# A change to a kernel

A Trainium2 kernel in raw Bass. Each change is traced through the code before it is run; then its result is given, and at the end why.

## The inputs

The reference program's inputs, by name, type and shape:

~~~text
L0_attn_x: float32 [2, 1024, 128]
L0_attn_norm_w: float32 [128]
L0_attn_Wq: float32 [128, 128]
L0_attn_Wk: float32 [128, 128]
L0_attn_Wv: float32 [128, 128]
L0_attn_Wqf: float32 [8, 16]
L0_attn_Wkf: float32 [8, 16]
L0_attn_Wout: float32 [256, 128]
L0_ffn_Wgate: float32 [128, 8]
L0_ffn_bgate: float32 [8]
L0_ffn_W1: float32 [8, 128, 256]
L0_ffn_b1: float32 [8, 256]
L0_ffn_W2: float32 [8, 128, 256]
L0_ffn_b2: float32 [8, 256]
L0_ffn_Wg: float32 [8, 256, 256]
L0_ffn_bg: float32 [8, 256]
L0_ffn_Wl: float32 [8, 256, 256]
L0_ffn_bl: float32 [8, 256]
L0_ffn_W3: float32 [8, 256, 128]
L0_ffn_b3: float32 [8, 128]
~~~

## The kernel

This version passes the check below. Parts that the changes do not touch are left out, as marked.

~~~python
from contextlib import ExitStack
import numpy as np
import concourse.bass as bass
from concourse import mybir
ALU = mybir.AluOpType
ACT = mybir.ActivationFunctionType
AX = mybir.AxisListType
F32 = mybir.dt.float32
BF16 = mybir.dt.bfloat16
B, T, D = 2, 1024, 128
H, HD = 16, 8
WINDOW = 64
CH = 128
NC = B * T // CH
GC = 4
NG = NC // GC
GT = GC * CH
UNITS = 4
UD = HD + 1
NF = UD * (UD + 1) // 2
FS = 48
PR = 2 * FS
NP = H // 2
SLOTS = [(0, 2), (1, 1), (2, 0), (0, 1), (1, 0), (0, 0)]
RUNS = [(0, 0, 0, 3), (3, 0, 1, 2), (5, 0, 2, 1)]
KP = HD * len(SLOTS)
ROW_VALID, ROW_ONE = KP + WINDOW, KP + WINDOW + 1
KR = KP + WINDOW + 2
BIG = -1.0e30
E, F = 8, 256
TOPK = 2
N = B * T
REGION = N + CH
ROW = D + 2 * E
NT = TOPK * N // CH + E
RESULTS = TOPK * N
EPS_LN, EPS_RMS, EPS_LIN = 1e-5, 1e-6, 1e-6
def constants():
# ... lines 39 to 41 left out
    sums = np.zeros((KR, 2, PR), np.float32)
# ... lines 43 to 56 left out
    keep = np.ones((128, NC + 1), np.float32)
# ... lines 58 to 70 left out
    c["iota8"] = np.tile(np.arange(E, dtype=np.float32), (128, 1))
    c["region0"] = np.tile(np.arange(E, dtype=np.float32) * REGION, (128, 1))
# ... lines 73 to 76 left out
    c["tiles"] = np.arange(NT, dtype=np.float32)[None]
# ... lines 78 to 85 left out
def build(nc, ins, con, out):
    with ExitStack() as ctx:
        sb = lambda n, s, d=F32: ctx.enter_context(nc.sbuf_tensor(n, s, d))
        sem = lambda n: ctx.enter_context(nc.semaphore(n))
        dram = lambda n, s, d=F32: nc.dram_tensor(n, s, d).ap()
        qa_parts = dram("qa_parts", (3, HD, 2, H, N), BF16)
# ... lines 92 to 94 left out
        ident = sb("ident", [128, 128])
        identb = sb("identb", [128, 128], BF16)
        sums = sb("sums", [KR, 2, PR], BF16)
        blockdiag = sb("blockdiag", [D, D])
        statemask = sb("statemask", [PR, 4 * UD])
        keep = sb("keep", [128, NC + 1])
        norm_w = sb("norm_w", [D, 1])
        wq = sb("wq", [D, D])
        wqT = sb("wqT", [D, D])
        wkv = sb("wkv", [D, 2, D])
        wout = sb("wout", [D, 2, D])
        wfeat = sb("wfeat", [16, 2, D])
        mblk = sb("mblk", [D, D])
        wa = sb("wa", [D, D])
        minus_half = sb("minus_half", [128, NC])
        x_all = sb("x_all", [CH, NC, D])
        stats = sb("stats", [CH, NC, 6])
        mv = sb("mv", [CH, NC, 2])
        vareps = sb("vareps", [CH, 2, NC])
        rstd = sb("rstd", [CH, NC])
        rboth = sb("rboth", [CH, NC])
        xscale = sb("xscale", [CH, NC])
        xbias = sb("xbias", [CH, NC])
        h_tok = sb("h_tok", [CH, GC, D])
        hT = sb("hT", [D, WINDOW + N])
        kv_tok = sb("kv_tok", [CH, NC, 3, D])
        rest = sb("rest", [D, 3, GT])
        w12_ = sb("w12", [D, E * 2 * F])
        wgl_ = sb("wgl", [128, E * 2 * 2 * F])
        qa = wgl_[:, 0:3 * N].bitcast(BF16).rearrange("p (a s t) -> p a s t", a=2, s=3)
# ... lines 125 to 128 left out
        u_tok = sb("u_tok", [CH, H, UD])
        usum = sb("usum", [CH, H])
        ut = sb("ut", [CH, H, UD])
        phik = sb("phik", [CH, 2, H, FS])
        v1 = sb("v1", [CH, 2, 2, H, 32])
        state = sb("state", [PR, H, 32])
# ... lines 135 to 151 left out
        wgate = sb("wgate", [D, E])
        bgate = sb("bgate", [128, E])
        iota8 = sb("iota8", [128, E])
        tokid = sb("tokid", [CH, NC])
        before = sb("before", [128, 128], BF16)
        ones = sb("ones", [128, 128], BF16)
        count = sb("count", [128, E])
        region0 = sb("region0", [128, E])
# ... lines 160 to 175 left out
        padrows = sb("padrows", [CH, ROW])
        tiles = sb("tiles", [1, NT])
# ... lines 178 to 185 left out
        w12 = w12_[:].rearrange("p (e f) -> p e f", e=E)
        wgl = wgl_[:].rearrange("p (e k f) -> p e k f", e=E, k=2)
        b12 = sb("b12", [128, E, 2 * F])
        b3 = sb("b3", [128, E, D])
# ... lines 190 to 205 left out
        res = [ks_[:].rearrange("p a w h t -> p (a w h t)").bitcast(F32)[:, 2048 * k:2048 * (k + 1)].rearrange("p (c d) -> p c d", c=NC) for k in range(2)]
        ps = ctx.enter_context(nc.psum_tensor("ps", [128, 8, 512], F32))
        SQ, ST, A, OUT0, OUT1, PHI, KV, TR = range(8)
        w_in, c_in, s_in = sem("w_in"), sem("c_in"), sem("s_in")
        x_in = [sem(f"x_in{g}") for g in range(NG)]
        zeroed = sem("zeroed")
        wstep, wstep_c = sem("wstep"), sem("wstep_c")
        mv_ready, ve_ready, pow_ready, rb_ready, h_ready = (sem(n) for n in ("mv_ready", "ve_ready", "pow_ready", "rb_ready", "h_ready"))
        hps_ready, hT_ready = sem("hps_ready"), sem("hT_ready")
        proj_ready, part0, rest1, part1, part2 = (sem(n) for n in ("proj_ready", "part0", "rest1", "part1", "part2"))
        kv_proj, kv_copied = sem("kv_proj"), sem("kv_copied")
        parts_out = [sem(f"parts_out{g}") for g in range(NG)]
        stack_in = [sem("stack_in0"), sem("stack_in1")]
        sq_ready, max_done, nh_done, mneg_ready = sem("sq_ready"), sem("max_done"), sem("nh_done"), sem("mneg_ready")
# ... lines 220 to 222 left out
        st_ready, exp_done, out_ready, evac_done = sem("st_ready"), sem("exp_done"), sem("out_ready"), sem("evac_done")
        t_lin, t_win, t_cat, cat_copied, wout_ready = (sem(n) for n in ("t_lin", "t_win", "t_cat", "cat_copied", "wout_ready"))
        z1, z2, norm_lin, norm_win = sem("z1"), sem("z2"), sem("norm_lin"), sem("norm_win")
        xaffine, xh_ready, x1_ready, st2_done, mv2_ready, ve2_ready, rstd2_ready, h2_ready = (
            sem(n) for n in ("xaffine", "xh_ready", "x1_ready", "st2_done", "mv2_ready", "ve2_ready", "rstd2_ready", "h2_ready"))
# ... lines 228 to 236 left out
        e_in, b_in = sem("e_in"), sem("b_in")
# ... lines 238 to 244 left out
        def settle(engine):
            engine.wait_ge(settled, 1)
        def computed(engine, value):
            if not isinstance(value, int):
                value = engine.snap(engine.to_reg(value))
            settle(engine)
            return value
# ... lines 252 to 254 left out
            def run(j, k, i, known, at):
                for d in places:
                    if at + d not in known and (not isinstance(j, int) or 0 <= j + d < NT):
                        known[at + d] = engine.value_load(table[0:1, 0, bass.ds(j + d, 1)], min_val=0, max_val=E - 1)
                step(j, k, turns(i, k), lambda d: known[at + d])
# ... lines 260 to 267 left out
            for j in range(NT - 4, NT + 2):
                run(j, j % 4, j // 4, known, j)
        x_dram = ins["x"].rearrange("b (c p) d -> p (b c) d", p=CH)
        N_W, N_C = 9, 16
        WRITES = 9
        STACKS = 16 * 3 * len(RUNS)
        split = lambda n: ins[n].rearrange("(a e) f -> a e f", a=1).to_broadcast([128, E, ins[n].shape[1]])
        def part_of(g, t, part):
            if t == 1:
                return kp[:, part, bass.ds(g * GT + WINDOW, GT)]
            return qa[:, t // 2, part, bass.ds(g * GT, GT)]
        def pad_regions(engine, experts):
            engine.wait_ge(tail_ready, 1)
            for e in experts:
                row = engine.value_load(tail_i[0:1, e:e + 1], min_val=0, max_val=E * REGION - CH)
                engine.dma_start(routed[bass.ds(row, CH), :], padrows[:]).then_inc(padded, 16)
        block = ctx.enter_context(nc.Block())
        @block.sync
        def _(sp):
            for g in range(NG):
                sp.dma_start(x_all[:, g * GC:(g + 1) * GC], x_dram[:, g * GC:(g + 1) * GC]).then_inc(x_in[g], 16)
            sp.wait_ge(w_in, 16 * N_W)
            for dst, name in ((identb, "identb"), (sums, "sums"), (statemask, "statemask"), (keep, "keep"), (iota8, "iota8"),
                              (region0, "region0"), (tokid, "tokid"), (before, "before"), (ones, "ones"), (padrows, "padrows"),
                              (tiles, "tiles"), (count, "region0")):
                sp.dma_start(dst[:].rearrange("r a f -> r (a f)") if name == "sums" else dst[:], con[name]).then_inc(c_in, 16)
            sp.dma_start(wout[:, 0, :], ins["Wout"][0:D, :]).then_inc(c_in, 16)
            sp.dma_start(wout[:, 1, :], ins["Wout"][D:2 * D, :]).then_inc(c_in, 16)
            sp.dma_start(wgate[:], ins["Wgate"]).then_inc(c_in, 16)
            sp.dma_start(bgate[:], ins["bgate"].rearrange("(a e) -> a e", a=1).to_broadcast([128, E])).then_inc(c_in, 16)
            for p in range(2):
                sp.dma_start(qs[KP:KR, p], con["qrows"]).then_inc(s_in, 16)
                sp.dma_start(as_[KP:KR, p], con["arows"]).then_inc(s_in, 16)
                for w in range(2):
                    sp.dma_start(ks[KP:KR, p, w], con["krows"]).then_inc(s_in, 16)
            sp.dma_start(b12[:, :, 0:F], split("b1")).then_inc(b_in, 16)
            sp.dma_start(b12[:, :, F:], split("b2")).then_inc(b_in, 16)
            sp.dma_start(b3[:], split("b3")).then_inc(b_in, 16)
            def write_parts(g):
                sp.wait_ge(part2, 3 * (g + 1))
                for p in range(3):
                    for t in range(2):
                        sp.dma_start(qa_parts[p, :, t, :, g * GT:(g + 1) * GT].rearrange("d h t -> h d t"),
                                     qa[:, t, p, g * GT:(g + 1) * GT]).then_inc(parts_out[g], 16)
                    lo = WINDOW + g * GT if g else 0
                    sp.dma_start(k_parts[2 - p, :, :, lo:WINDOW + (g + 1) * GT].rearrange("d h t -> h d t"),
                                 kp[:, p, lo:WINDOW + (g + 1) * GT]).then_inc(parts_out[g], 16)
            def load_stack(c, p, i):
                if not isinstance(c, int) or c >= 2:
                    sp.wait_ge(out_ready, UNITS * (2 * i + p - 1))
                for s, qp, kpp, n in RUNS:
                    rows = slice(HD * s, HD * (s + n))
                    sp.dma_start(qas[rows, p].rearrange("r a h t -> r (a h) t"),
                                 qa_parts[qp:qp + n, :, :, :, bass.ds(c * CH, CH)].rearrange("s d a h t -> (s d) (a h) t")).then_inc(stack_in[p], 16)
                    for w in range(2):
                        sp.dma_start(ks[rows, p, w],
                                     k_parts[kpp:kpp + n, :, :, bass.ds(c * CH + w * WINDOW, CH)].rearrange("s d h t -> (s d) h t")).then_inc(stack_in[p], 16)
                if p == 0:
                    sp.dma_start(ks[ROW_VALID:ROW_VALID + 1, p, 0], con["valid"][bass.ds(c, 1)]).then_inc(stack_in[p], 16)
            write_parts(0)
            sp.wait_ge(parts_out[0], 16 * WRITES)
            sp.wait_ge(s_in, 16 * 8)
            load_stack(0, 0, 0)
            load_stack(1, 1, 0)
            for g in range(1, NG):
                write_parts(g)
            for g in range(1, NG):
                sp.wait_ge(parts_out[g], 16 * WRITES)
            for c in range(2, 4):
                load_stack(c, c % 2, c // 2)
            with sp.Fori(2, NC // 2) as i:
                for p in range(2):
                    load_stack(i * 2 + p, p, i)
            sp.wait_ge(phik_ready, NC)
            sp.dma_start(bgl[:, :, 0:F], split("bg")).then_inc(b_in, 16)
            sp.dma_start(bgl[:, :, F:], split("bl")).then_inc(b_in, 16)
            for k in range(2):
                sp.dma_start(w3[:, :, k, :], ins["W3"][:, k * 128:(k + 1) * 128, :].rearrange("e d f -> d e f")).then_inc(b_in, 16)
            sp.dma_start(routed[E * REGION:E * REGION + CH, :], padrows[:]).then_inc(padded, 16)
            pad_regions(sp, range(0, E // 2))
            sp.wait_ge(table_ready, 1)
# ... lines 349 to 364 left out
            for g in range(NG):
                for k in range(2):
                    lo = k * N + g * GT
                    sp.dma_start(res[k][:, g * GC:(g + 1) * GC], results[lo:lo + GT, :].rearrange("(c p) d -> p c d", p=CH)).then_inc(res_in[g], 16)
            for g in range(NG):
                sp.wait_ge(out_sum, g + 1)
                sp.dma_start(out.rearrange("b (c p) d -> p (b c) d", p=CH)[:, g * GC:(g + 1) * GC], x_all[:, g * GC:(g + 1) * GC]).then_inc(done, 16)
            sp.wait_ge(done, 16 * NG)
        @block.tensor
        def _(pe):
            mm = nc.tensor.matmul
            pe.wait_ge(w_in, 16 * N_W)
            mm(ps[:, TR, 0:D], wfeat[:, 0, :], wfeat[:, 1, :], start=True, stop=True).then_inc(wstep, 1)
            pe.wait_ge(wstep_c, 1)
            mm(ps[:, A, 0:D], wqT[:], mblk[:], start=True, stop=True).then_inc(wstep, 1)
            def transposes(g):
                pe.wait_ge(h_ready, g + 1)
                if not isinstance(g, int) or g:
                    pe.wait_ge(hT_ready, g)
                for cc in range(GC):
                    t = nc.tensor.transpose(ps[:, TR, cc * CH:(cc + 1) * CH], h_tok[:, cc, :], ident[:])
                t.then_inc(hps_ready, 1)
            def group(g, last):
                pe.wait_ge(hT_ready, g + 1)
                pe.wait_ge(wstep_c, 2)
                for t, w in enumerate((wq[:], wkv[:, 0, :], wa[:])):
                    if not isinstance(g, int) or g:
                        pe.wait_ge(rest1, 3 * (g - 1) + t + 1)
                    mm(ps[:, SQ + t, :], w, hT[:, bass.ds(g * GT + WINDOW, GT)], start=True, stop=True).then_inc(proj_ready, 1)
                if not last:
                    transposes(g + 1)
                for cc in range(GC):
                    bank, lo = OUT0 + cc % 2, g * GT + cc * CH
                    if not isinstance(g, int) or g or cc > 1:
                        pe.wait_ge(kv_copied, GC * g + cc - 1)
                    mm(ps[:, bank, 0:2 * D], hT[:, lo + WINDOW:lo + WINDOW + CH], wkv[:].rearrange("p a d -> p (a d)"),
                       start=True, stop=True)
                    mm(ps[:, bank, 2 * D:3 * D], hT[:, lo:lo + CH], wkv[:, 1, :],
                       start=True, stop=True).then_inc(kv_proj, 1)
            transposes(0)
            for g in range(NG):
                group(g, g == NG - 1)
            pe.wait_ge(kv_copied, NC)
            pe.wait_ge(rest1, 3 * NG)
            pe.wait_ge(c_in, 16 * N_C)
            def post(c, u, p):
                static = isinstance(c, int)
                has = [not static or 0 <= c - k < NC for k in range(4)]
                if u == 0 and has[1]:
                    pe.wait_ge(evac_done, UNITS * c)
                    if not static or c > 1:
                        pe.wait_ge(x1_ready, c - 1)
# ... lines 417 to 598 left out
        @block.scalar
        def _(act):
            a_ = nc.scalar.activation
            for dst, src in ((wfeat[:, 0, :], ins["WqfT"]), (wfeat[:, 1, :], ins["WkfT"]), (blockdiag[:], con["blockdiag"]), (wqT[:], ins["WqT"]),
                             (ident[:], con["ident"]), (norm_w[:], ins["norm_w"].rearrange("(d a) -> d a", a=1)), (wq[:], ins["Wq"]),
                             (wkv[:, 0, :], ins["Wk"]), (wkv[:, 1, :], ins["Wv"])):
                act.dma_start(dst, src).then_inc(w_in, 16)
            act.wait_ge(w_in, 16 * N_W)
            act.wait_ge(wstep, 2)
            nc.scalar.mul(wa[:], ps[:, A, 0:D], 0.5).then_inc(wstep_c, 1)
            def normed(g):
                act.wait_ge(hps_ready, g + 1)
                a_(hT[:, bass.ds(g * GT + WINDOW, GT)], ps[:, TR, :], ACT.Copy, scale=norm_w[:, 0:1]).then_inc(hT_ready, 1)
            def group(g, last):
                for t in range(3):
                    act.wait_ge(proj_ready, 3 * g + t + 1)
                    a_(part_of(g, t, 0), ps[:, SQ + t, :], ACT.Copy, scale=float(HD) ** -0.5 if t == 0 else 1.0).then_inc(part0, 1)
                for t in range(3):
                    act.wait_ge(rest1, 3 * g + t + 1)
                    nc.scalar.copy(part_of(g, t, 1), rest[:, t, :]).then_inc(part1, 1)
                if not last:
                    normed(g + 1)
                for cc in range(GC):
                    act.wait_ge(kv_proj, g * GC + cc + 1)
                    nc.scalar.copy(kv_tok[:, bass.ds(g * GC + cc, 1)].rearrange("p a w d -> p (a w d)"),
                                   ps[:, OUT0 + cc % 2, 0:3 * D]).then_inc(kv_copied, 1)
            normed(0)
            group(0, False)
            with act.Fori(1, NG - 1) as g:
                group(g, False)
            group(NG - 1, True)
            def post(c, u):
                static = isinstance(c, int)
                has = [not static or 0 <= c - k < NC for k in range(4)]
                if u == 0 and has[3]:
                    act.wait_ge(r_gap, c - 2)
                    a_(egap[:], gap[:], ACT.Exp).then_inc(r_egap, 1)
                if u == 1 and has[1]:
                    if not static or c > 1:
                        act.wait_ge(x1_ready, c - 1)
                    a_(xh[:], x_all[:, bass.ds(c - 1, 1), :].rearrange("p a d -> p (a d)"), ACT.Identity,
                       scale=xscale[:, bass.ds(c - 1, 1)], bias=xbias[:, bass.ds(c - 1, 1)]).then_inc(xh_ready, 1)
                if u == 2 and (has[1] or has[2]):
                    lo, hi = (0 if has[1] else 2), (3 if has[2] else 2)
                    act.wait_ge(t_cat, c)
                    nc.scalar.copy(catT[:, lo:hi].rearrange("p k t -> p (k t)"), ps[:, TR, lo * CH:hi * CH]).then_inc(cat_copied, 1)
# ... lines 645 to 651 left out
            def chunk(c, p):
                for u in range(UNITS):
                    n = c * UNITS + u
                    early = isinstance(n, int)
                    j, hf = u // 2, u % 2
                    bank = OUT0 + u % 2
                    if not (early and c == 0):
                        post(c, u)
                    act.wait_ge(st_ready, n + 1)
                    a_(pmat[:, u % 2].rearrange("p g t -> p (g t)"), ps[:, ST, :], ACT.Exp).then_inc(exp_done, 1)
                    if not early or c < NC - 1 or u < 3:
                        squares(n + 1, (u + 1) % 4)
                    act.wait_ge(out_ready, n + 1)
                    if u == 0 and (not early or n > 4):
                        act.wait_ge(t_win, c - 1)
                    nc.scalar.copy(linT[:, p, u, :], ps[:, bank, 0:CH])
                    nc.scalar.copy(winT[:, p, 2 * hf:2 * hf + 2, j * WINDOW:(j + 1) * WINDOW],
                                   ps[:, bank, CH:2 * CH].rearrange("p (s t) -> p s t", s=2)).then_inc(evac_done, 1)
            act.wait_ge(xaffine, 1)
            squares(0, 0)
            weights = [(w12[:, :, 0:F], ins["W1"]), (w12[:, :, F:], ins["W2"])] + [
                (wgl[:, :, k, lo:lo + F], ins[n][:, k * 128:(k + 1) * 128, :]) for k in range(2) for lo, n in ((0, "Wg"), (F, "Wl"))]
            def weights_in(some):
                for dst, src in some:
                    act.dma_start(dst, src.rearrange("e d f -> d e f")).then_inc(e_in, 16)
            for c in range(4):
                chunk(c, c % 2)
                if c == 0:
                    for g in range(NG):
                        act.wait_ge(parts_out[g], 16 * WRITES)
                weights_in(weights[c:c + 1])
            with act.Fori(2, NC // 2 - 1) as i:
                for p in range(2):
                    chunk(i * 2 + p, p)
            for c in range(NC - 2, NC):
                chunk(c, c % 2)
                weights_in(weights[4 + c - (NC - 2):][:1])
            for c in range(NC, NC + 3):
                for u in range(UNITS):
                    post(c, u)
# ... lines 692 to 721 left out
        def _(dve):
            v = nc.vector
            v.memset(hT[:, 0:WINDOW], 0.0).then_inc(settled, 1)
            for c in range(NC):
                if c % GC == 0:
                    dve.wait_ge(x_in[c // GC], 16)
                v.bn_stats(stats[:, c, :], x_all[:, c, :]).then_inc(mv_ready, 1)
            for c in range(NC):
                if c % GC == 0:
                    dve.wait_ge(mv_ready, NC)
                v.bn_aggr(mv[:, c, :], stats[:, c, :]).then_inc(mv_ready, 1)
            dve.wait_ge(mv_ready, 2 * NC)
            var = mv[:, :, 1]
            v.tensor_scalar(vareps[:, 0, :], var, EPS_LN, None, ALU.add).then_inc(ve_ready, 1)
            dve.wait_ge(pow_ready, 1)
            v.tensor_tensor(rboth[:], rstd[:], rstd[:], ALU.mult).then_inc(rb_ready, 1)
            v.scalar_tensor_tensor(out=xbias[:], in0=mv[:, :, 0], scalar=-1.0, in1=rstd[:], op0=ALU.mult, op1=ALU.mult)
            v.tensor_scalar(xscale[:], rstd[:], 1.0, None, ALU.add).then_inc(xaffine, 1)
            dve.wait_ge(rb_ready, 1)
            v.tensor_tensor(rboth[:], rboth[:], var, ALU.mult).then_inc(rb_ready, 1)
            dve.wait_ge(rb_ready, 2)
            v.tensor_scalar(vareps[:, 1, :], rboth[:], EPS_RMS, None, ALU.add).then_inc(ve_ready, 1)
            dve.wait_ge(w_in, 16 * N_W)
            dve.wait_ge(wstep, 1)
            v.tensor_tensor(mblk[:], ps[:, TR, 0:D], blockdiag[:], ALU.mult).then_inc(wstep_c, 1)
            dve.wait_ge(pow_ready, 2)
            v.tensor_tensor(rboth[:], vareps[:, 1, :], rstd[:], ALU.mult).then_inc(rb_ready, 1)
            dve.wait_ge(rb_ready, 3)
            def key_features(c, p):
                static = isinstance(c, int)
                if not static or c > 1:
                    dve.wait_ge(out_ready, UNITS * (c - 1))
                    dve.wait_ge(phik_ready, c)
                if not static or c:
                    dve.wait_ge(cross_ready, c)
                if static and c < 2:
                    dve.wait_ge(kv_copied, NC if c else GC)
                v.tensor_copy(v1[:, p, 1, :, 0:HD], kv_tok[:, bass.ds(c, 1), 1, :].rearrange("p a (h d) -> p (a h) d", h=H))
                v.tensor_copy(v1[:, p, 0, :, 0:HD], kv_tok[:, bass.ds(c, 1), 2, :].rearrange("p a (h d) -> p (a h) d", h=H))
                v.tensor_copy(u_tok[:, :, 1:UD], kv_tok[:, bass.ds(c, 1), 0, :].rearrange("p a (h d) -> p (a h) d", h=H)).then_inc(us, 1)
                dve.wait_ge(us, c * 2 + 1)
                v.tensor_reduce(usum[:], u_tok[:], AX.X, ALU.add).then_inc(us, 1)
                dve.wait_ge(us, c * 2 + 2)
                v.scalar_tensor_tensor(out=ut[:], in0=u_tok[:], scalar=2.0, in1=usum[:].to_broadcast([CH, H, UD]),
                                       op0=ALU.mult, op1=ALU.subtract).then_inc(ut_done, 1)
                dve.wait_ge(ut_done, c + 1)
                v.tensor_tensor(phik[:, p, :, 0:UD], ut[:], u_tok[:], ALU.mult).then_inc(phik_ready, 1)
            def rows(g):
                if not isinstance(g, int) or g:
                    dve.wait_ge(hps_ready, g)
                for cc in range(GC):
                    at = bass.ds(g * GC + cc, 1)
                    t = v.tensor_scalar(h_tok[:, cc, :], x_all[:, at, :].rearrange("p a d -> p (a d)"),
                                        mv[:, at, 0:1].rearrange("p a d -> p (a d)"), rboth[:, at], ALU.subtract, ALU.mult)
                t.then_inc(h_ready, 1)
            def group(g, last):
                if not last:
                    rows(g + 1)
                for t in range(3):
                    dve.wait_ge(part0, 3 * g + t + 1)
                    if t == 0 and (not isinstance(g, int) or g):
                        dve.wait_ge(part2, 3 * g)
                    v.scalar_tensor_tensor(out=rest[:, t, :], in0=ps[:, SQ + t, :], scalar=float(HD) ** -0.5 if t == 0 else 1.0,
                                           in1=part_of(g, t, 0), op0=ALU.mult, op1=ALU.subtract).then_inc(rest1, 1)
                for t in range(3):
                    dve.wait_ge(part1, 3 * g + t + 1)
                    v.tensor_tensor(part_of(g, t, 2), rest[:, t, :], part_of(g, t, 1), ALU.subtract).then_inc(part2, 1)
            rows(0)
            dve.wait_ge(zeroed, 7)
            group(0, False)
            key_features(0, 0)
            with dve.Fori(1, NG - 1) as g:
                group(g, False)
            group(NG - 1, True)
            dve.wait_ge(c_in, 16 * N_C)
            def post(c, u, p, i):
                static = isinstance(c, int)
                has = [not static or 0 <= c - k < NC for k in range(4)]
                tr = ps[:, TR, :].rearrange("p (h f) -> p h f", f=32)
                z3 = zrec[:].rearrange("p (h a) -> p h a", a=1)
                if u == 0:
                    n = c - 2
                    if has[3]:
                        dve.wait_ge(r_egap, n)
                        v.tensor_scalar(wsum[:], egap[:], 1.0, None, ALU.add).then_inc(r_ws, 1)
                    if has[1]:
                        dve.wait_ge(t_lin, c)
                        v.tensor_scalar(z3, tr[:, :, HD:UD], EPS_LIN, None, ALU.add).then_inc(z1, 1)
                    if has[3]:
                        dve.wait_ge(r_ws, n)
# ... lines 812 to 1025 left out
            for g in range(NG):
                at = slice(g * GC, (g + 1) * GC)
                dve.wait_ge(res_in[g], 32)
                v.tensor_tensor(res[0][:, at], res[0][:, at], res[1][:, at], ALU.add).then_inc(res_sum, 1)
                dve.wait_ge(res_sum, g + 1)
                v.tensor_tensor(x_all[:, at], x_all[:, at], res[0][:, at], ALU.add).then_inc(out_sum, 1)
        @block.gpsimd
        def _(pool):
            q = nc.gpsimd
            q.memset(minus_half[:], -0.5).then_inc(zeroed, 1)
            q.memset(v1[:], 0.0).then_inc(zeroed, 1)
            q.memset(kp[:, :, 0:WINDOW], 0.0).then_inc(zeroed, 1)
            q.memset(state[:], 0.0).then_inc(zeroed, 1)
            q.memset(phik[:], 0.0).then_inc(zeroed, 1)
            q.memset(u_tok[:, :, 0:1], 1.0).then_inc(zeroed, 1)
            pool.wait_ge(zeroed, 6)
            q.memset(v1[:, :, :, :, HD:HD + 1], 1.0).then_inc(zeroed, 1)
            for k in range(2):
                pool.wait_ge(ve_ready, k + 1)
                q.tensor_tensor(rstd[:] if k == 0 else vareps[:, 1, :], vareps[:, k, :], minus_half[:], ALU.pow).then_inc(pow_ready, 1)
            def cross_products(c, p, part):
                if part == 0:
                    pool.wait_ge(us, computed(pool, c * 2 + 1))
                at = UD
                for dl in range(1, UD):
# ... lines 1051 to 1058 left out
            def post(c, u, p, i):
                static = isinstance(c, int)
                has = [not static or 0 <= c - k < NC for k in range(4)]
                if u == 1 and has[3]:
                    if not static or c > 4:
                        pool.wait_ge(scattered[1 - p], computed(pool, 32 * (i - 2 + p)))
                    pool.wait_ge(h2_ready, computed(pool, c - 2))
                    q.tensor_copy(routed_row[:, 1 - p, 0:D], h2[:, 1 - p, :]).then_inc(staged, 1)
                if u == 3 and has[1]:
                    pool.wait_ge(ve2_ready, computed(pool, c))
                    q.tensor_tensor(rstd2[:], ve2[:], minus_half[:, 0:1], ALU.pow).then_inc(rstd2_ready, 1)
                if u == 3 and has[3]:
                    pool.wait_ge(r_slot, computed(pool, c - 2))
                    pool.wait_ge(r_row, computed(pool, c - 2))
                    pool.wait_ge(staged, computed(pool, c - 2))
                    scatter(1 - p, 0)
                    if static and c == NC + 2:
                        scatter(1 - p, 1)
                if u == 0 and (not static or 0 <= c - 4 < NC - 1):
                    scatter(p, 1)
            def chunk(c, p, i):
                first = isinstance(c, int) and c == 0
                for u in range(UNITS):
                    n = c * UNITS + u
                    pool.wait_ge(square_done, computed(pool, n + 1))
                    q.affine_select(out=amat[:, u % 2], in_=amat[:, u % 2], compare_op=ALU.is_ge, fill=0.0, base=0,
                                    pattern=[[0, 4], [1, CH]], channel_multiplier=-1).then_inc(amask_ready, 1)
                    if u >= 2 and not (isinstance(c, int) and c == NC - 1):
                        cross_products(c + 1, 1 - p, u - 2)
                    if not first:
                        post(c, u, p, i)
# ... lines 1090 to 1108 left out
_NAMES = {"x": "L0_attn_x", "norm_w": "L0_attn_norm_w", "Wq": "L0_attn_Wq", "Wk": "L0_attn_Wk", "Wv": "L0_attn_Wv", "Wout": "L0_attn_Wout",
          **{n: "L0_ffn_" + n for n in ("Wgate", "bgate", "W1", "b1", "W2", "b2", "Wg", "bg", "Wl", "bl", "W3", "b3")}}
def kernel(**inputs):
# ... lines 1112 to 1115 left out
    arrays["WqfT"] = np.ascontiguousarray(np.tile(np.transpose(inputs["L0_attn_Wqf"]), (1, H)))
    arrays["WkfT"] = np.ascontiguousarray(np.tile(np.transpose(inputs["L0_attn_Wkf"]), (1, H)))
    con = constants()
    nc = _bacc.Bacc("TRN2", target_bir_lowering=False, num_devices=1)
    feed, ins, cin = {}, {}, {}
    for group, aps, pre in ((arrays, ins, "in_"), (con, cin, "const_")):
        for k, a in group.items():
            feed[pre + k] = a
            aps[k] = nc.dram_tensor(pre + k, a.shape, mybir.dt.from_np(a.dtype), kind="ExternalInput").ap()
    out = nc.dram_tensor("out", (B, T, D), F32, kind="ExternalOutput").ap()
# ... lines 1126 to 1129 left out
~~~

## The check

Each version is built for the chip and then run in the instruction-level simulator with its race detector on. The run must end, and the outputs must be finite and agree with the reference within bounds. A version can fail by a data race, a semaphore race, a deadlock, NaN or inf, wrong values, a read of memory that it has not written, or a refusal by the build. The simulator fills memory that was never written with NaN and refuses most reads of bytes that still belong to an earlier tile.

## Change 1, to the kernel above

~~~diff
--- before.py
+++ after.py
@@ -206,14 +206,14 @@
         res = [ks_[:].rearrange("p a w h t -> p (a w h t)").bitcast(F32)[:, 2048 * k:2048 * (k + 1)].rearrange("p (c d) -> p c d", c=NC) for k in range(2)]
         ps = ctx.enter_context(nc.psum_tensor("ps", [128, 8, 512], F32))
         SQ, ST, A, OUT0, OUT1, PHI, KV, TR = range(8)
-        w_in, c_in, s_in = sem("w_in"), sem("c_in"), sem("s_in")
+        i_in, w_in, f_in, c_in, r_in, s_in = (sem(n) for n in ("i_in", "w_in", "f_in", "c_in", "r_in", "s_in"))
         x_in = [sem(f"x_in{g}") for g in range(NG)]
         zeroed = sem("zeroed")
         wstep, wstep_c = sem("wstep"), sem("wstep_c")
         mv_ready, ve_ready, pow_ready, rb_ready, h_ready = (sem(n) for n in ("mv_ready", "ve_ready", "pow_ready", "rb_ready", "h_ready"))
         hps_ready, hT_ready = sem("hps_ready"), sem("hT_ready")
         proj_ready, part0, rest1, part1, part2 = (sem(n) for n in ("proj_ready", "part0", "rest1", "part1", "part2"))
-        kv_proj, kv_copied = sem("kv_proj"), sem("kv_copied")
+        kv_proj, kv_even, kv_odd = sem("kv_proj"), sem("kv_even"), sem("kv_odd")
         parts_out = [sem(f"parts_out{g}") for g in range(NG)]
         stack_in = [sem("stack_in0"), sem("stack_in1")]
         sq_ready, max_done, nh_done, mneg_ready = sem("sq_ready"), sem("max_done"), sem("nh_done"), sem("mneg_ready")
@@ -268,8 +268,8 @@
             for j in range(NT - 4, NT + 2):
                 run(j, j % 4, j // 4, known, j)
         x_dram = ins["x"].rearrange("b (c p) d -> p (b c) d", p=CH)
-        N_W, N_C = 9, 16
-        WRITES = 9
+        N_W, N_F, N_C, N_R = 3, 4, 4, 12
+        WRITES = 6
         STACKS = 16 * 3 * len(RUNS)
         split = lambda n: ins[n].rearrange("(a e) f -> a e f", a=1).to_broadcast([128, E, ins[n].shape[1]])
         def part_of(g, t, part):
@@ -286,35 +286,35 @@
         def _(sp):
             for g in range(NG):
                 sp.dma_start(x_all[:, g * GC:(g + 1) * GC], x_dram[:, g * GC:(g + 1) * GC]).then_inc(x_in[g], 16)
-            sp.wait_ge(w_in, 16 * N_W)
-            for dst, name in ((identb, "identb"), (sums, "sums"), (statemask, "statemask"), (keep, "keep"), (iota8, "iota8"),
-                              (region0, "region0"), (tokid, "tokid"), (before, "before"), (ones, "ones"), (padrows, "padrows"),
-                              (tiles, "tiles"), (count, "region0")):
-                sp.dma_start(dst[:].rearrange("r a f -> r (a f)") if name == "sums" else dst[:], con[name]).then_inc(c_in, 16)
-            sp.dma_start(wout[:, 0, :], ins["Wout"][0:D, :]).then_inc(c_in, 16)
-            sp.dma_start(wout[:, 1, :], ins["Wout"][D:2 * D, :]).then_inc(c_in, 16)
-            sp.dma_start(wgate[:], ins["Wgate"]).then_inc(c_in, 16)
-            sp.dma_start(bgate[:], ins["bgate"].rearrange("(a e) -> a e", a=1).to_broadcast([128, E])).then_inc(c_in, 16)
+            for dst, src in ((wfeat[:, 0, :], ins["WqfT"]), (wfeat[:, 1, :], ins["WkfT"]), (blockdiag[:], con["blockdiag"]), (wqT[:], ins["WqT"])):
+                sp.dma_start(dst, src).then_inc(f_in, 16)
             for p in range(2):
                 sp.dma_start(qs[KP:KR, p], con["qrows"]).then_inc(s_in, 16)
                 sp.dma_start(as_[KP:KR, p], con["arows"]).then_inc(s_in, 16)
                 for w in range(2):
                     sp.dma_start(ks[KP:KR, p, w], con["krows"]).then_inc(s_in, 16)
-            sp.dma_start(b12[:, :, 0:F], split("b1")).then_inc(b_in, 16)
-            sp.dma_start(b12[:, :, F:], split("b2")).then_inc(b_in, 16)
-            sp.dma_start(b3[:], split("b3")).then_inc(b_in, 16)
+            for dst, name in ((identb, "identb"), (sums, "sums"), (statemask, "statemask"), (keep, "keep")):
+                sp.dma_start(dst[:].rearrange("r a f -> r (a f)") if name == "sums" else dst[:], con[name]).then_inc(c_in, 16)
+            def router_in():
+                for dst, name in ((iota8, "iota8"), (region0, "region0"), (tokid, "tokid"), (before, "before"), (ones, "ones"),
+                                  (padrows, "padrows"), (tiles, "tiles"), (count, "region0")):
+                    sp.dma_start(dst[:], con[name]).then_inc(r_in, 16)
+                sp.dma_start(wout[:, 0, :], ins["Wout"][0:D, :]).then_inc(r_in, 16)
+                sp.dma_start(wout[:, 1, :], ins["Wout"][D:2 * D, :]).then_inc(r_in, 16)
+                sp.dma_start(wgate[:], ins["Wgate"]).then_inc(r_in, 16)
+                sp.dma_start(bgate[:], ins["bgate"].rearrange("(a e) -> a e", a=1).to_broadcast([128, E])).then_inc(r_in, 16)
             def write_parts(g):
                 sp.wait_ge(part2, 3 * (g + 1))
                 for p in range(3):
-                    for t in range(2):
-                        sp.dma_start(qa_parts[p, :, t, :, g * GT:(g + 1) * GT].rearrange("d h t -> h d t"),
-                                     qa[:, t, p, g * GT:(g + 1) * GT]).then_inc(parts_out[g], 16)
+                    sp.dma_start(qa_parts[p, :, :, :, g * GT:(g + 1) * GT].rearrange("d a h t -> h d a t"),
+                                 qa[:, :, p, g * GT:(g + 1) * GT]).then_inc(parts_out[g], 16)
                     lo = WINDOW + g * GT if g else 0
                     sp.dma_start(k_parts[2 - p, :, :, lo:WINDOW + (g + 1) * GT].rearrange("d h t -> h d t"),
                                  kp[:, p, lo:WINDOW + (g + 1) * GT]).then_inc(parts_out[g], 16)
-            def load_stack(c, p, i):
-                if not isinstance(c, int) or c >= 2:
-                    sp.wait_ge(out_ready, UNITS * (2 * i + p - 1))
+            def load_stack(c):
+                p = c % 2
+                if c >= 2:
+                    sp.wait_ge(out_ready, UNITS * (c - 1))
                 for s, qp, kpp, n in RUNS:
                     rows = slice(HD * s, HD * (s + n))
                     sp.dma_start(qas[rows, p].rearrange("r a h t -> r (a h) t"),
@@ -327,17 +327,22 @@
             write_parts(0)
             sp.wait_ge(parts_out[0], 16 * WRITES)
             sp.wait_ge(s_in, 16 * 8)
-            load_stack(0, 0, 0)
-            load_stack(1, 1, 0)
-            for g in range(1, NG):
+            load_stack(0)
+            write_parts(1)
+            load_stack(1)
+            router_in()
+            for g in range(2, NG):
                 write_parts(g)
             for g in range(1, NG):
                 sp.wait_ge(parts_out[g], 16 * WRITES)
-            for c in range(2, 4):
-                load_stack(c, c % 2, c // 2)
-            with sp.Fori(2, NC // 2) as i:
-                for p in range(2):
-                    load_stack(i * 2 + p, p, i)
+            pieces = [(w12[:, :, 0:F], ins["W1"].rearrange("e d f -> d e f"), e_in), (w12[:, :, F:], ins["W2"].rearrange("e d f -> d e f"), e_in)] + [
+                (wgl[:, :, k, lo:lo + F], ins[n][:, k * 128:(k + 1) * 128, :].rearrange("e d f -> d e f"), e_in)
+                for k in range(2) for lo, n in ((0, "Wg"), (F, "Wl"))] + [
+                (b12[:, :, 0:F], split("b1"), b_in), (b12[:, :, F:], split("b2"), b_in), (b3[:], split("b3"), b_in)]
+            for c in range(2, NC):
+                load_stack(c)
+                for dst, src, got in pieces[c - 3:c - 2] if c >= 3 else ():
+                    sp.dma_start(dst, src).then_inc(got, 16)
             sp.wait_ge(phik_ready, NC)
             sp.dma_start(bgl[:, :, 0:F], split("bg")).then_inc(b_in, 16)
             sp.dma_start(bgl[:, :, F:], split("bl")).then_inc(b_in, 16)
@@ -373,10 +378,11 @@
         @block.tensor
         def _(pe):
             mm = nc.tensor.matmul
-            pe.wait_ge(w_in, 16 * N_W)
-            mm(ps[:, TR, 0:D], wfeat[:, 0, :], wfeat[:, 1, :], start=True, stop=True).then_inc(wstep, 1)
-            pe.wait_ge(wstep_c, 1)
-            mm(ps[:, A, 0:D], wqT[:], mblk[:], start=True, stop=True).then_inc(wstep, 1)
+            def weights_folded():
+                pe.wait_ge(f_in, 16 * N_F)
+                mm(ps[:, KV, 0:D], wfeat[:, 0, :], wfeat[:, 1, :], start=True, stop=True).then_inc(wstep, 1)
+                pe.wait_ge(wstep_c, 1)
+                mm(ps[:, PHI, 0:D], wqT[:], mblk[:], start=True, stop=True).then_inc(wstep, 1)
             def transposes(g):
                 pe.wait_ge(h_ready, g + 1)
                 if not isinstance(g, int) or g:
@@ -386,29 +392,37 @@
                 t.then_inc(hps_ready, 1)
             def group(g, last):
                 pe.wait_ge(hT_ready, g + 1)
-                pe.wait_ge(wstep_c, 2)
+                if not g:
+                    pe.wait_ge(w_in, 16 * N_W)
                 for t, w in enumerate((wq[:], wkv[:, 0, :], wa[:])):
                     if not isinstance(g, int) or g:
                         pe.wait_ge(rest1, 3 * (g - 1) + t + 1)
+                    if not g and t == 2:
+                        weights_folded()
+                        pe.wait_ge(wstep_c, 2)
                     mm(ps[:, SQ + t, :], w, hT[:, bass.ds(g * GT + WINDOW, GT)], start=True, stop=True).then_inc(proj_ready, 1)
                 if not last:
                     transposes(g + 1)
                 for cc in range(GC):
                     bank, lo = OUT0 + cc % 2, g * GT + cc * CH
                     if not isinstance(g, int) or g or cc > 1:
-                        pe.wait_ge(kv_copied, GC * g + cc - 1)
+                        pe.wait_ge((kv_even, kv_odd)[cc % 2], (GC * g + cc) // 2)
                     mm(ps[:, bank, 0:2 * D], hT[:, lo + WINDOW:lo + WINDOW + CH], wkv[:].rearrange("p a d -> p (a d)"),
                        start=True, stop=True)
                     mm(ps[:, bank, 2 * D:3 * D], hT[:, lo:lo + CH], wkv[:, 1, :],
                        start=True, stop=True).then_inc(kv_proj, 1)
+            pe.wait_ge(i_in, 16)
             transposes(0)
             for g in range(NG):
                 group(g, g == NG - 1)
-            pe.wait_ge(kv_copied, NC)
+            pe.wait_ge(kv_even, NC // 2)
+            pe.wait_ge(kv_odd, NC // 2)
             pe.wait_ge(rest1, 3 * NG)
             pe.wait_ge(c_in, 16 * N_C)
             def post(c, u, p):
                 static = isinstance(c, int)
+                if static and c == 1 and u == 0:
+                    pe.wait_ge(r_in, 16 * N_R)
                 has = [not static or 0 <= c - k < NC for k in range(4)]
                 if u == 0 and has[1]:
                     pe.wait_ge(evac_done, UNITS * c)
@@ -599,18 +613,19 @@
         @block.scalar
         def _(act):
             a_ = nc.scalar.activation
-            for dst, src in ((wfeat[:, 0, :], ins["WqfT"]), (wfeat[:, 1, :], ins["WkfT"]), (blockdiag[:], con["blockdiag"]), (wqT[:], ins["WqT"]),
-                             (ident[:], con["ident"]), (norm_w[:], ins["norm_w"].rearrange("(d a) -> d a", a=1)), (wq[:], ins["Wq"]),
-                             (wkv[:, 0, :], ins["Wk"]), (wkv[:, 1, :], ins["Wv"])):
+            act.dma_start(ident[:], con["ident"]).then_inc(i_in, 16)
+            act.dma_start(norm_w[:], ins["norm_w"].rearrange("(d a) -> d a", a=1)).then_inc(i_in, 16)
+            for dst, src in ((wq[:], ins["Wq"]), (wkv[:, 0, :], ins["Wk"]), (wkv[:, 1, :], ins["Wv"])):
                 act.dma_start(dst, src).then_inc(w_in, 16)
-            act.wait_ge(w_in, 16 * N_W)
-            act.wait_ge(wstep, 2)
-            nc.scalar.mul(wa[:], ps[:, A, 0:D], 0.5).then_inc(wstep_c, 1)
+            act.wait_ge(i_in, 32)
             def normed(g):
                 act.wait_ge(hps_ready, g + 1)
                 a_(hT[:, bass.ds(g * GT + WINDOW, GT)], ps[:, TR, :], ACT.Copy, scale=norm_w[:, 0:1]).then_inc(hT_ready, 1)
             def group(g, last):
                 for t in range(3):
+                    if not g and t == 2:
+                        act.wait_ge(wstep, 2)
+                        nc.scalar.mul(wa[:], ps[:, PHI, 0:D], 0.5).then_inc(wstep_c, 1)
                     act.wait_ge(proj_ready, 3 * g + t + 1)
                     a_(part_of(g, t, 0), ps[:, SQ + t, :], ACT.Copy, scale=float(HD) ** -0.5 if t == 0 else 1.0).then_inc(part0, 1)
                 for t in range(3):
@@ -618,15 +633,12 @@
                     nc.scalar.copy(part_of(g, t, 1), rest[:, t, :]).then_inc(part1, 1)
                 if not last:
                     normed(g + 1)
-                for cc in range(GC):
+                for cc in range(0, GC, 2):
                     act.wait_ge(kv_proj, g * GC + cc + 1)
-                    nc.scalar.copy(kv_tok[:, bass.ds(g * GC + cc, 1)].rearrange("p a w d -> p (a w d)"),
-                                   ps[:, OUT0 + cc % 2, 0:3 * D]).then_inc(kv_copied, 1)
+                    nc.scalar.copy(kv_tok[:, g * GC + cc].rearrange("p w d -> p (w d)"), ps[:, OUT0, 0:3 * D]).then_inc(kv_even, 1)
             normed(0)
-            group(0, False)
-            with act.Fori(1, NG - 1) as g:
-                group(g, False)
-            group(NG - 1, True)
+            for g in range(NG):
+                group(g, g == NG - 1)
             def post(c, u):
                 static = isinstance(c, int)
                 has = [not static or 0 <= c - k < NC for k in range(4)]
@@ -669,23 +681,13 @@
                                    ps[:, bank, CH:2 * CH].rearrange("p (s t) -> p s t", s=2)).then_inc(evac_done, 1)
             act.wait_ge(xaffine, 1)
             squares(0, 0)
-            weights = [(w12[:, :, 0:F], ins["W1"]), (w12[:, :, F:], ins["W2"])] + [
-                (wgl[:, :, k, lo:lo + F], ins[n][:, k * 128:(k + 1) * 128, :]) for k in range(2) for lo, n in ((0, "Wg"), (F, "Wl"))]
-            def weights_in(some):
-                for dst, src in some:
-                    act.dma_start(dst, src.rearrange("e d f -> d e f")).then_inc(e_in, 16)
             for c in range(4):
                 chunk(c, c % 2)
-                if c == 0:
-                    for g in range(NG):
-                        act.wait_ge(parts_out[g], 16 * WRITES)
-                weights_in(weights[c:c + 1])
             with act.Fori(2, NC // 2 - 1) as i:
                 for p in range(2):
                     chunk(i * 2 + p, p)
             for c in range(NC - 2, NC):
                 chunk(c, c % 2)
-                weights_in(weights[4 + c - (NC - 2):][:1])
             for c in range(NC, NC + 3):
                 for u in range(UNITS):
                     post(c, u)
@@ -722,31 +724,27 @@
         def _(dve):
             v = nc.vector
             v.memset(hT[:, 0:WINDOW], 0.0).then_inc(settled, 1)
-            for c in range(NC):
-                if c % GC == 0:
-                    dve.wait_ge(x_in[c // GC], 16)
-                v.bn_stats(stats[:, c, :], x_all[:, c, :]).then_inc(mv_ready, 1)
-            for c in range(NC):
-                if c % GC == 0:
-                    dve.wait_ge(mv_ready, NC)
-                v.bn_aggr(mv[:, c, :], stats[:, c, :]).then_inc(mv_ready, 1)
-            dve.wait_ge(mv_ready, 2 * NC)
             var = mv[:, :, 1]
-            v.tensor_scalar(vareps[:, 0, :], var, EPS_LN, None, ALU.add).then_inc(ve_ready, 1)
-            dve.wait_ge(pow_ready, 1)
-            v.tensor_tensor(rboth[:], rstd[:], rstd[:], ALU.mult).then_inc(rb_ready, 1)
-            v.scalar_tensor_tensor(out=xbias[:], in0=mv[:, :, 0], scalar=-1.0, in1=rstd[:], op0=ALU.mult, op1=ALU.mult)
-            v.tensor_scalar(xscale[:], rstd[:], 1.0, None, ALU.add).then_inc(xaffine, 1)
-            dve.wait_ge(rb_ready, 1)
-            v.tensor_tensor(rboth[:], rboth[:], var, ALU.mult).then_inc(rb_ready, 1)
-            dve.wait_ge(rb_ready, 2)
-            v.tensor_scalar(vareps[:, 1, :], rboth[:], EPS_RMS, None, ALU.add).then_inc(ve_ready, 1)
-            dve.wait_ge(w_in, 16 * N_W)
-            dve.wait_ge(wstep, 1)
-            v.tensor_tensor(mblk[:], ps[:, TR, 0:D], blockdiag[:], ALU.mult).then_inc(wstep_c, 1)
-            dve.wait_ge(pow_ready, 2)
-            v.tensor_tensor(rboth[:], vareps[:, 1, :], rstd[:], ALU.mult).then_inc(rb_ready, 1)
-            dve.wait_ge(rb_ready, 3)
+            def statistics(g):
+                at = slice(g * GC, (g + 1) * GC)
+                dve.wait_ge(x_in[g], 16)
+                for c in range(g * GC, (g + 1) * GC):
+                    t = v.bn_stats(stats[:, c, :], x_all[:, c, :])
+                t.then_inc(mv_ready, 1)
+                dve.wait_ge(mv_ready, 2 * g + 1)
+                for c in range(g * GC, (g + 1) * GC):
+                    t = v.bn_aggr(mv[:, c, :], stats[:, c, :])
+                t.then_inc(mv_ready, 1)
+                dve.wait_ge(mv_ready, 2 * g + 2)
+                v.tensor_scalar(vareps[:, 1, at], var[:, at], 1.0 + EPS_RMS, EPS_RMS * EPS_LN, ALU.mult, ALU.add).then_inc(ve_ready, 1)
+            def residual_affine():
+                dve.wait_ge(pow_ready, NG + 1)
+                v.scalar_tensor_tensor(out=xbias[:], in0=mv[:, :, 0], scalar=-1.0, in1=rstd[:], op0=ALU.mult, op1=ALU.mult)
+                v.tensor_scalar(xscale[:], rstd[:], 1.0, None, ALU.add).then_inc(xaffine, 1)
+            def weights_masked():
+                dve.wait_ge(f_in, 16 * N_F)
+                dve.wait_ge(wstep, 1)
+                v.tensor_tensor(mblk[:], ps[:, KV, 0:D], blockdiag[:], ALU.mult).then_inc(wstep_c, 1)
             def key_features(c, p):
                 static = isinstance(c, int)
                 if not static or c > 1:
@@ -755,7 +753,8 @@
                 if not static or c:
                     dve.wait_ge(cross_ready, c)
                 if static and c < 2:
-                    dve.wait_ge(kv_copied, NC if c else GC)
+                    dve.wait_ge(kv_even, (NC if c else GC) // 2)
+                    dve.wait_ge(kv_odd, (NC if c else GC) // 2)
                 v.tensor_copy(v1[:, p, 1, :, 0:HD], kv_tok[:, bass.ds(c, 1), 1, :].rearrange("p a (h d) -> p (a h) d", h=H))
                 v.tensor_copy(v1[:, p, 0, :, 0:HD], kv_tok[:, bass.ds(c, 1), 2, :].rearrange("p a (h d) -> p (a h) d", h=H))
                 v.tensor_copy(u_tok[:, :, 1:UD], kv_tok[:, bass.ds(c, 1), 0, :].rearrange("p a (h d) -> p (a h) d", h=H)).then_inc(us, 1)
@@ -767,35 +766,44 @@
                 dve.wait_ge(ut_done, c + 1)
                 v.tensor_tensor(phik[:, p, :, 0:UD], ut[:], u_tok[:], ALU.mult).then_inc(phik_ready, 1)
             def rows(g):
-                if not isinstance(g, int) or g:
+                dve.wait_ge(pow_ready, g + 1)
+                if g:
                     dve.wait_ge(hps_ready, g)
                 for cc in range(GC):
-                    at = bass.ds(g * GC + cc, 1)
-                    t = v.tensor_scalar(h_tok[:, cc, :], x_all[:, at, :].rearrange("p a d -> p (a d)"),
-                                        mv[:, at, 0:1].rearrange("p a d -> p (a d)"), rboth[:, at], ALU.subtract, ALU.mult)
+                    at = g * GC + cc
+                    t = v.tensor_scalar(h_tok[:, cc, :], x_all[:, at, :], mv[:, at, 0:1], rboth[:, at:at + 1], ALU.subtract, ALU.mult)
                 t.then_inc(h_ready, 1)
             def group(g, last):
                 if not last:
                     rows(g + 1)
                 for t in range(3):
+                    if not g and t == 1:
+                        weights_masked()
                     dve.wait_ge(part0, 3 * g + t + 1)
-                    if t == 0 and (not isinstance(g, int) or g):
+                    if t == 0 and g:
                         dve.wait_ge(part2, 3 * g)
                     v.scalar_tensor_tensor(out=rest[:, t, :], in0=ps[:, SQ + t, :], scalar=float(HD) ** -0.5 if t == 0 else 1.0,
                                            in1=part_of(g, t, 0), op0=ALU.mult, op1=ALU.subtract).then_inc(rest1, 1)
-                for t in range(3):
-                    dve.wait_ge(part1, 3 * g + t + 1)
-                    v.tensor_tensor(part_of(g, t, 2), rest[:, t, :], part_of(g, t, 1), ALU.subtract).then_inc(part2, 1)
+                dve.wait_ge(part1, 3 * g + 1)
+                v.tensor_tensor(part_of(g, 0, 2), rest[:, 0, :], part_of(g, 0, 1), ALU.subtract).then_inc(part2, 1)
+                for cc in range(1, GC, 2):
+                    dve.wait_ge(kv_proj, g * GC + cc + 1)
+                    v.tensor_copy(kv_tok[:, g * GC + cc].rearrange("p w d -> p (w d)"), ps[:, OUT1, 0:3 * D]).then_inc(kv_odd, 1)
+            statistics(0)
             rows(0)
+            for g in range(1, NG):
+                statistics(g)
             dve.wait_ge(zeroed, 7)
             group(0, False)
             key_features(0, 0)
-            with dve.Fori(1, NG - 1) as g:
-                group(g, False)
-            group(NG - 1, True)
+            for g in range(1, NG):
+                group(g, g == NG - 1)
+            residual_affine()
             dve.wait_ge(c_in, 16 * N_C)
             def post(c, u, p, i):
                 static = isinstance(c, int)
+                if static and c == 1 and u == 0:
+                    dve.wait_ge(r_in, 16 * N_R)
                 has = [not static or 0 <= c - k < NC for k in range(4)]
                 tr = ps[:, TR, :].rearrange("p (h f) -> p h f", f=32)
                 z3 = zrec[:].rearrange("p (h a) -> p h a", a=1)
@@ -1035,14 +1043,24 @@
             q.memset(minus_half[:], -0.5).then_inc(zeroed, 1)
             q.memset(v1[:], 0.0).then_inc(zeroed, 1)
             q.memset(kp[:, :, 0:WINDOW], 0.0).then_inc(zeroed, 1)
-            q.memset(state[:], 0.0).then_inc(zeroed, 1)
-            q.memset(phik[:], 0.0).then_inc(zeroed, 1)
-            q.memset(u_tok[:, :, 0:1], 1.0).then_inc(zeroed, 1)
-            pool.wait_ge(zeroed, 6)
+            pool.wait_ge(zeroed, 3)
             q.memset(v1[:, :, :, :, HD:HD + 1], 1.0).then_inc(zeroed, 1)
-            for k in range(2):
-                pool.wait_ge(ve_ready, k + 1)
-                q.tensor_tensor(rstd[:] if k == 0 else vareps[:, 1, :], vareps[:, k, :], minus_half[:], ALU.pow).then_inc(pow_ready, 1)
+            for g in range(NG):
+                at = slice(g * GC, (g + 1) * GC)
+                pool.wait_ge(ve_ready, g + 1)
+                q.tensor_tensor(rboth[:, at], vareps[:, 1, at], minus_half[:, at], ALU.pow).then_inc(pow_ready, 1)
+                if g == 0:
+                    q.memset(state[:], 0.0).then_inc(zeroed, 1)
+                    q.memset(phik[:], 0.0).then_inc(zeroed, 1)
+                    q.memset(u_tok[:, :, 0:1], 1.0).then_inc(zeroed, 1)
+            for g in range(NG):
+                for t in range(1, 3):
+                    pool.wait_ge(part1, 3 * g + t + 1)
+                    q.tensor_tensor(part_of(g, t, 2), rest[:, t, :], part_of(g, t, 1), ALU.subtract).then_inc(part2, 1)
+                if g == 0:
+                    q.tensor_scalar(vareps[:, 0, :], mv[:, :, 1], EPS_LN, None, ALU.add).then_inc(rb_ready, 1)
+                    pool.wait_ge(rb_ready, 1)
+                    q.tensor_tensor(rstd[:], vareps[:, 0, :], minus_half[:], ALU.pow).then_inc(pow_ready, 1)
             def cross_products(c, p, part):
                 if part == 0:
                     pool.wait_ge(us, computed(pool, c * 2 + 1))
~~~

### Trace

1. The diff, in its order.
 - Semaphores: `i_in, w_in, f_in, c_in, r_in, s_in` replace three; `kv_even`, `kv_odd` replace `kv_copied`. N_W=3, N_F=4, N_C=4, N_R=12, WRITES=6.
 - sync: `wfeat`, `blockdiag`, `wqT` on `f_in`; four constants on `c_in`; `router_in` on `r_in`; q parts written with one DMA per part; stacks unrolled; expert weights and b12/b3 moved between stacks.
 - tensor: weight folding moves to banks KV and PHI, inside group 0; new `pe.wait_ge(i_in, 16)`; kv waits split; `r_in` wait in `post`.
 - scalar: `ident`, `norm_w` on `i_in`; `wa` inside group 0; even kv copies only; loop unrolled; weight loads removed.
 - vector: statistics per group; one formula for `vareps[:, 1]`; part 2 only for t=0; odd kv copies; `residual_affine` later.
 - gpsimd: pow per group, memsets moved, part 2 for t=1,2, `rstd` after group 0.

2. DMA counts. `f_in` gets 4 DMAs, 64, and both readers wait for 64. `w_in` gets wq and two wkv halves, 48, and PE waits for 48. `c_in` gets 4, waited at 64. `r_in` gets 8+4=12, waited at 192. `parts_out[g]` gets 3×(1+1)=6, waited at 96. These are all full totals, so no subset can meet them.

3. `i_in`. Two DMAs raise it: `act.dma_start(ident[:], con["ident"]).then_inc(i_in, 16)` and then the `norm_w` load, also `then_inc(i_in, 16)`. The total is 32. Scalar waits for 32, which is complete. Tensor does `pe.wait_ge(i_in, 16)` and then `transposes(0)`, which reads `ident[:]`. Can 16 be reached without ident being complete? No wait stands between the two `dma_start` lines, so both are in flight together. The Trainium skill's DMA page says that completion is not FIFO per issuing engine and that two in-flight DMAs sharing a semaphore can fill each other's count. ident has 128 partitions and is spread over 16 engines; norm_w is one small column. 8 of each can meet the wait while ident rows are missing.

4. Is there another order that protects ident? `transposes(0)` also waits `h_ready` 1, which follows `rows(0)`, `pow_ready`, `ve_ready` and `x_in[0]`. None of these descends from `i_in`. Scalar's 32 wait precedes `normed(0)`, but that needs `hps_ready`, which is raised after the transposes. PE's `w_in` wait is in `group`, later. So the count 16 is the only guard, and it is met by different increments. This one stands.

5. Folding, group 0. PE issues t=0, t=1, then waits `f_in` 64 and writes KV, `wstep` 1. DVE finishes t=0, masks and raises `wstep_c` 1. PE writes PHI, `wstep` 2. ACT at t=2 writes `wa`, `wstep_c` 2. PE then does t=2. Each party's earlier needs (`part0` 1, `proj_ready` 1) are already supplied, so there is no cycle. PE is in PHI while DVE has finished KV, so the banks are separate.

6. kv copies. PE at g=0, cc=2 waits `kv_even` 1; cc=3 `kv_odd` 1; g=1, cc=0 `kv_even` 2, cc=1 `kv_odd` 2; g=3, cc=3 `kv_odd` 7. Each names precisely the previous copy out of that bank. ACT adds 2 per group to `kv_even`, DVE 2 per group to `kv_odd`, 8 each at the end. `key_features(0, 0)` waits 2 and 2; c=1 waits 8 and 8. All counts agree.

7. `part2` with two producers. Could sync's `part2` 3 mix in group 1 increments? DVE waits `part2` 3g before rest[0] of group g, and Pool's group g work needs `part1` values that descend from that group's `rest1`. For g=1 nothing is raised until 3 is reached; for g=3 nothing until 9. Exactly three increments per group, so the waits are unambiguous, and reuse of `rest` is covered too.

8. Statistics. `mv_ready` goes 1,2 for g=0 and 7,8 for g=3; `ve_ready` ends at 4. Pool's `rboth` slices raise `pow_ready` 1 to 4, and `rstd` raises 5, matched by `NG + 1`. Algebra: (var+e)^-½ times (var/(var+e)+r)^-½ equals (var(1+r)+re)^-½, as coded. Pool reads whole `mv` only after `ve_ready` 4, so it is written. The operands are SBUF, legal for Pool.

9. Zeroing. Three memsets, wait 3, one more, then three after the first pow: 7. DVE waits 7 before `group(0)`, so `phik`, `u_tok` and `kp`'s leading 64 columns precede their readers, and `minus_half` is covered by Pool's own wait of 3.

10. Stacks. `load_stack(1)` reads k columns up to 128+64+128=320, while group 0 wrote up to 576; `write_parts(1)` starts at 576. No overlap. c=2 comes after all `parts_out`. W1 goes at c=3, wgl pieces at c=5 to 8, after the `parts_out` waits that free `qa`. The q write walks h, d, a, t against partition, a, t: same element order.

11. Router data. DVE and PE wait for 192 at `post` c=1, u=0; `padrows` on sync follows `phik_ready` 16, later than that DVE wait. The bodies of `chunk` and most of `post` are left out, so other readers there are not judged.

12. Weighing. Most of the change holds: counts, banks and reuse are closed. The exception is `pe.wait_ge(i_in, 16)` over two unordered DMAs with a total of 32. It lies at the start of PE's stream, before any other candidate, and is a property of the wait rather than of timing. The unordered read of `ident` is its consequence. The forecast is a semaphore race reported on `i_in`.

Verdict before the run: it fails with a semaphore race (chance of passing: 10 in 100).

### Result

The version failed with a semaphore race.

~~~text
SemaphoreRace: PE (I-570) waits for semaphore $100 i_in >= 16, which can be met by Activation (I-4214) (incremented it to 16) and also by Activation (I-4215) (incremented it to 32): on hardware the wait may pass after either.
~~~

## Trying a fix

Step 3 already found this fault: `i_in` 16 can be met by either Activation DMA, I-4214 or I-4215, while PE (I-570) needs `ident`. The repair can count both: the total is 32, as scalar's own wait already has it.

~~~diff
--- before.py
+++ after.py
@@ -412,5 +412,5 @@
                     mm(ps[:, bank, 2 * D:3 * D], hT[:, lo:lo + CH], wkv[:, 1, :],
                        start=True, stop=True).then_inc(kv_proj, 1)
-            pe.wait_ge(i_in, 16)
+            pe.wait_ge(i_in, 32)
             transposes(0)
             for g in range(NG):
~~~

At 32 both loads have landed, whichever finishes first, and nothing else raises `i_in`, so no other increment can meet the wait. Neither DMA depends on PE, so no cycle arises. The printed totals for `f_in`, `w_in`, `c_in`, `r_in` and `parts_out` are whole. The remaining risk is a fault that this one hid, most likely a left-out reader of the router data or of `b_in` and `e_in`, whose loads moved. Chance of passing: 82 in 100.

The patched version passed the check.

The pass bears out that the short count on `i_in` was the fault, and that no further one shows in this check; the patched version was not run on a chip. The patch cures it with more order than needed: `transposes(0)` reads `ident` but now waits for the `norm_w` load too, so that overlap is given up. A semaphore of its own for `norm_w` would keep it.

## Why change 1 failed

The deciding rule is the Trainium skill's, on its DMA page: two DMAs in flight on one semaphore can fill each other's count, and only the full total proves that the data landed. A chip could therefore transpose with a partly loaded `ident`; that was not run. Before the change `ident` came in under `w_in`, where tensor waited for `16 * N_W`, 144, the full total of nine loads.

The trace in hindsight. Step 3 decided it, and step 4 closed the other orders; both hold. Step 11 orders `padrows` by where `key_features` and `post` are called in lines left out, so its claim that sync reads it later than the vector wait rests on a guess. The patched version keeps the folding, the split kv copies, the two-engine `part2` and the moved loads unchanged, so the checker accepts them; that settles nothing about a chip.

To carry over. When loads are regrouped onto new semaphores so that one engine can start earlier, compare every wait with the total of all DMAs that raise that semaphore while in flight. Where several loads are in flight on one semaphore, a wait for one load's share needs a semaphore of its own for that load, unless the other loads are ordered after the wait or after the increments that it counts.
